# A change to a kernel

A Trainium2 kernel in Tile for eight cores. Each change is traced through the code before it is run; then its result is given, and at the end why.

## The inputs

From the reference program:

~~~python
kernel_name = 'mk_seq_preln_d1_jaxref_r8_046dd5'
~~~

The reference program's inputs, by name, type and shape, before any split over the cores:

~~~text
L0_attn_hidden_states: bfloat16 [8, 512, 256]
L0_attn_q_w: bfloat16 [2048, 256]
L0_attn_q_b: bfloat16 [2048]
L0_attn_k_w: bfloat16 [2048, 256]
L0_attn_k_b: bfloat16 [2048]
L0_attn_v_w: bfloat16 [2048, 256]
L0_attn_v_b: bfloat16 [2048]
L0_attn_a_w: bfloat16 [16, 256]
L0_attn_a_b: bfloat16 [16]
L0_attn_b_w: bfloat16 [16, 256]
L0_attn_b_b: bfloat16 [16]
L0_attn_og_w: bfloat16 [2048, 256]
L0_attn_o_w: bfloat16 [256, 2048]
L0_attn_o_b: bfloat16 [256]
L0_ffn_w_fc: bfloat16 [640, 256]
L0_ffn_w_proj: bfloat16 [256, 640]
~~~

## The kernel

This version passes the check below.

~~~python
import concourse.bass as bass
import concourse.tile as tile
from concourse import mybir
from concourse.masks import make_identity
F32 = mybir.dt.float32
BF16 = mybir.dt.bfloat16
AF = mybir.ActivationFunctionType
ALU = mybir.AluOpType
NH, D, H, L = 16, 128, 256, 512
NT = L // 128
HF = 640
NF = HF // 128
BLOCKS = [(0, 2), (2, 1), (3, 1)]
NB = len(BLOCKS)
LN_EPS = 1e-5
NORM_EPS2 = float(D) * 1e-24
def input_shard_spec():
    return {"L0_attn_hidden_states": (("core_a", "core_b", "hbm"), None, None)}
def kernel(tc, ins, outs):
    nc = tc.nc
    x_d = ins["L0_attn_hidden_states"][0]
    out_d = outs[0]
    import contextlib
    with contextlib.ExitStack() as es:
        cst = es.enter_context(tc.sbuf_pool(name="cst", bufs=1))
        wk = es.enter_context(tc.sbuf_pool(name="wk", bufs=4))
        ps = es.enter_context(tc.psum_pool(name="ps", bufs=6))
        psy = es.enter_context(tc.psum_pool(name="psy", bufs=2))
        dr = es.enter_context(tc.tile_pool(name="dr", bufs=1, space=bass.MemoryType.DRAM))
        def mm(shape, dtype=F32, name="mm"):
            return ps.tile(shape, dtype, tag="mm", name=name)
        ET = mybir.EngineType
        es.enter_context(tc.manual_schedule(engines={ET.PE, ET.Activation, ET.DVE, ET.Pool}))
        xt = cst.tile([128, NT, H], BF16, name="xt")
        xv = x_d.rearrange("(t p) f -> p t f", p=128)
        nc.sync.dma_start(out=xt[:, 0:2, :], in_=xv[:, 0:2, :])
        nc.scalar.dma_start(out=xt[:, 2:4, :], in_=xv[:, 2:4, :])
        qkb_row = cst.tile([32, D], BF16, name="qkb_row")
        nc.scalar.dma_start(out=qkb_row[0:16, :], in_=ins["L0_attn_q_b"][:].rearrange("(h d) -> h d", d=D))
        nc.scalar.dma_start(out=qkb_row[16:32, :], in_=ins["L0_attn_k_b"][:].rearrange("(h d) -> h d", d=D))
        wT = {}
        for nm in ("q", "k", "v", "og"):
            wT[nm] = cst.tile([128, 2, NH * D], BF16, name=f"w{nm}T")
        bwT = cst.tile([128, 2, NH], BF16, name="bwT")
        owT = cst.tile([128, NH, H], BF16, name="owT")
        fcT = cst.tile([128, 2, HF], BF16, name="fcT")
        pjT = cst.tile([128, NF, H], BF16, name="pjT")
        vb = cst.tile([128, NH * D], BF16, name="vb")
        ob = cst.tile([128, H], BF16, name="ob")
        bb = cst.tile([128, NH], BF16, name="bb")
        def wload(nm, g):
            sl = slice(g * 512, (g + 1) * 512)
            nc.sync.dma_start_transpose(out=wT[nm][:, :, sl], in_=ins[f"L0_attn_{nm}_w"][sl, :])
        wload("q", 0)
        wload("k", 0)
        nc.sync.dma_start_transpose(out=bwT[:], in_=ins["L0_attn_b_w"][:, :])
        nc.sync.dma_start(out=bb[:], in_=ins["L0_attn_b_b"][:].partition_broadcast(128))
        for g in range(1, 4):
            wload("q", g)
            wload("k", g)
        wload("v", 0)
        wload("og", 0)
        nc.sync.dma_start(out=vb[:], in_=ins["L0_attn_v_b"][:].partition_broadcast(128))
        nc.sync.dma_start_transpose(out=owT[:], in_=ins["L0_attn_o_w"][:, :])
        nc.sync.dma_start_transpose(out=fcT[:], in_=ins["L0_ffn_w_fc"][:, :])
        nc.sync.dma_start_transpose(out=pjT[:], in_=ins["L0_ffn_w_proj"][:, :])
        for g in range(1, 4):
            wload("og", g)
            wload("v", g)
        nc.sync.dma_start(out=ob[:], in_=ins["L0_attn_o_b"][:].partition_broadcast(128))
        wz = cst.tile([128, 512], BF16, name="wz")
        nc.vector.memset(wz[:], 0.0)
        eps_t = cst.tile([128, 1], F32, name="eps_t")
        nc.vector.memset(eps_t[:], LN_EPS)
        ones_c = cst.tile([128, 1], BF16, name="ones_c")
        nc.vector.memset(ones_c[:], 1.0)
        ones_f = cst.tile([128, 128], F32, name="ones_f")
        nc.vector.memset(ones_f[:], 1.0)
        dummy = cst.tile([128, 1], F32, name="dummy")
        nc.scalar.activation(dummy[:], eps_t[:], AF.Sqrt)
        ident = cst.tile([128, 128], BF16, name="ident")
        make_identity(nc, ident[:])
        mask = cst.tile([128, 128], BF16, name="mask")
        nc.gpsimd.memset(mask[:], 1.0)
        nc.gpsimd.affine_select(out=mask[:], in_=mask[:], compare_op=ALU.is_ge, fill=0.0, base=0,
                                pattern=[[1, 128]], channel_multiplier=-1)
        nc.gpsimd.memset(mask[0:64, 64:128], 0.0)
        wps = mm([128, 512], name="warm")
        def warm(n, cols=512):
            for _ in range(n):
                nc.tensor.matmul(wps[:, 0:cols], lhsT=wz[:, 0:128], rhs=wz[:, 0:cols], start=True, stop=True)
        warm(10)
        I32 = mybir.dt.int32
        def rsqrt_steps(eng, w, y, n, nm):
            ti = wk.tile([128, n], I32, name=f"nt{nm}", bufs=2)
            a = wk.tile([128, n], F32, name=f"na{nm}", bufs=2)
            eng.tensor_scalar(ti[:], w.bitcast(I32), 1, None, ALU.arith_shift_right)
            yield
            eng.tensor_scalar(y.bitcast(I32), ti[:], -1.0, 1597463007.0, ALU.mult, ALU.add)
            yield
            for _ in range(3):
                eng.tensor_tensor(a[:], y, y, ALU.mult)
                yield
                eng.scalar_tensor_tensor(a[:], a[:], -0.5, w, ALU.mult, ALU.mult)
                yield
                eng.scalar_tensor_tensor(y, a[:], 1.5, y, ALU.add, ALU.mult)
                yield
        def normalize(eng, dst, src, mean, rs):
            if eng == "act":
                nb = wk.tile([128, 1], F32, name="nb")
                nc.vector.scalar_tensor_tensor(nb[:], mean, -1.0, rs, ALU.mult, ALU.mult)
                nc.scalar.activation(dst, src, AF.Identity, scale=rs, bias=nb[:])
            else:
                eng.tensor_scalar(dst, src, mean, rs, ALU.subtract, ALU.mult)
        hsT = cst.tile([128, 2, L], BF16, name="hsT")
        mv1 = cst.tile([128, NT, 2], F32, name="mv1")
        rs1 = cst.tile([128, NT], F32, name="rs1")
        for half in range(2):
            for t in (2 * half, 2 * half + 1):
                st = wk.tile([128, 6], F32, name="st1")
                nc.vector.bn_stats(out=st[:], in_=xt[:, t, :])
                nc.vector.bn_aggr(out=mv1[:, t, :], in_=st[:])
            hl = slice(2 * half, 2 * half + 2)
            nc.scalar.activation(rs1[:, hl], mv1[:, hl, 1], AF.Sqrt, bias=eps_t[:])
        tps = []
        for half in range(2):
            hl = slice(2 * half, 2 * half + 2)
            nc.vector.reciprocal(rs1[:, hl], rs1[:, hl])
            for t in (2 * half, 2 * half + 1):
                hs = wk.tile([128, H], BF16, name="hs1")
                normalize("act" if t == 3 else nc.vector, hs[:], xt[:, t, :], mv1[:, t, 0:1], rs1[:, t:t + 1])
                tp = mm([128, 2, 128], BF16, name="tp1")
                for kb in range(2):
                    nc.tensor.transpose(tp[:, kb, :], hs[:, kb * 128:(kb + 1) * 128], ident[:])
                warm(1, 256)
                tps.append(tp)
        for t in (0, 1, 2, 3):
            dst = hsT[:, :, t * 128:(t + 1) * 128]
            if t == 3:
                nc.vector.tensor_copy(dst, tps[t][:])
            else:
                nc.scalar.copy(dst, tps[t][:])
        bps = mm([128, 32], BF16, name="bps")
        nc.tensor.transpose(bps[:], qkb_row[:], ident[0:32, 0:32])
        qkb = cst.tile([128, 32], F32, name="qkb")
        nc.vector.tensor_copy(qkb[:], bps[:])
        qT = cst.tile([128, NH, L], BF16, name="qT")
        kT = cst.tile([128, NH, L], BF16, name="kT")
        ssq = psy.tile([128, 2, 2, 8, NT], F32, name="ssq", tag="y")
        rn = cst.tile([128, 2, 2, 8, NT], F32, name="rn")
        rqd = dr.tile([64, 128], BF16, name="rqd")
        rqbc = cst.tile([128, NH * L], BF16, name="rqbc")
        sqs = {}
        K_ON_ACT = (4, 6, 7, 9, 11, 13, 15)
        Q_SQ_DVE = (3, 8, 13)
        def qk_proj(h):
            for j, (nm, dst) in enumerate((("q", qT), ("k", kT))):
                p = mm([128, L], name="qk")
                for kb in range(2):
                    nc.tensor.matmul(p[:], lhsT=wT[nm][:, kb, h * D:(h + 1) * D], rhs=hsT[:, kb, :],
                                     start=kb == 0, stop=kb == 1)
                bias = qkb[:, j * 16 + h:j * 16 + h + 1]
                if j == 1 and h not in K_ON_ACT:
                    nc.vector.tensor_scalar(dst[:, h, :], p[:], bias, None, ALU.add)
                else:
                    nc.scalar.activation(dst[:, h, :], p[:], AF.Identity, bias=bias)
                sq = wk.tile([128, L], BF16, name=f"sq{j}")
                eng = nc.gpsimd if j == 0 and h not in Q_SQ_DVE else nc.vector
                eng.tensor_tensor(sq[:], dst[:, h, :], dst[:, h, :], ALU.mult)
                sqs[h, j] = sq
        def qk_sums(h):
            for j in range(2):
                sq = sqs.pop((h, j))
                for t in range(NT):
                    nc.tensor.matmul(ssq[:, h // 8, j, h % 8, t:t + 1], lhsT=sq[:, t * 128:(t + 1) * 128],
                                     rhs=ones_c[:], start=True, stop=True)
        bz = cst.tile([128, NT, NH], F32, name="bz")
        beta = cst.tile([128, NH, NT], F32, name="beta")
        rkb = cst.tile([128, NH, NT], F32, name="rkb")
        def norm_steps(g):
            w = wk.tile([128, 64], F32, name="nw", bufs=2)
            nc.vector.tensor_scalar(w[:], ssq[:, g, :, :, :].rearrange("p a h t -> p (a h t)"), NORM_EPS2, None,
                                    ALU.max)
            yield
            y = rn[:, g, :, :, :].rearrange("p a h t -> p (a h t)")
            yield from rsqrt_steps(nc.vector, w[:], y, 64, "n")
            rqb = wk.tile([128, 32], BF16, name="rqb", bufs=2)
            nc.vector.tensor_copy(rqb[:], rn[:, g, 0, :, :].rearrange("p h t -> p (h t)"))
            yield
            rqp = mm([32, 128], BF16, name="rqp")
            nc.tensor.transpose(rqp[:], rqb[:], ident[:])
            nc.vector.tensor_tensor(rkb[:, g * 8:(g + 1) * 8, :], rn[:, g, 1, :, :],
                                    beta[:, g * 8:(g + 1) * 8, :], ALU.mult)
            yield
            rqs = wk.tile([32, 128], BF16, name="rqs", bufs=2)
            nc.vector.tensor_copy(rqs[:], rqp[:])
            nc.sync.dma_start(out=rqd[g * 32:(g + 1) * 32, :], in_=rqs[:])
            sl = slice(g * 8 * L, (g + 1) * 8 * L)
            src = rqd[g * 32:(g + 1) * 32, :].rearrange("a b -> (a b)")
            nc.sync.dma_start(out=rqbc[:, sl], in_=src.partition_broadcast(128))
            yield
        def beta_logits():
            bp = mm([128, NT, NH], name="bp")
            for t in range(NT):
                for kb in range(2):
                    nc.tensor.matmul(bp[:, t, :], lhsT=hsT[:, kb, t * 128:(t + 1) * 128], rhs=bwT[:, kb, :],
                                     start=kb == 0, stop=kb == 1)
            nc.vector.tensor_tensor(bz[:], bp[:], bb[:].unsqueeze(1).to_broadcast([128, NT, NH]), ALU.add)
        def betas():
            nc.scalar.activation(beta[:].rearrange("p h t -> p t h"), bz[:], AF.Softplus)
            nc.scalar.activation(dummy[:], eps_t[:], AF.Silu)
        tern = {}
        fsc = cst.tile([128, 1], F32, name="fsc")
        def tern_steps(w, nm):
            wf = w[:].rearrange("p a b -> p (a b)")
            n = wf.shape[1]
            C = n // 5
            ab = cst.tile([128, 5], F32, name=f"ab{nm}")
            for c in range(5):
                nc.vector.tensor_reduce(ab[:, c:c + 1], wf[:, c * C:(c + 1) * C], mybir.AxisListType.X, ALU.add,
                                        apply_absolute_value=True)
                yield
            p = mm([128, 5], name=f"abp{nm}")
            nc.tensor.matmul(p[:], lhsT=ones_f[:], rhs=ab[:], start=True, stop=True)
            s = cst.tile([128, 1], F32, name=f"abs{nm}")
            nc.vector.tensor_reduce(s[:], p[:], mybir.AxisListType.X, ALU.add)
            m = cst.tile([128, 1], F32, name=f"mean{nm}")
            nc.vector.tensor_scalar(m[:], s[:], 1.0 / (n * 128), 1e-5, ALU.mult, ALU.max)
            yield
            th = cst.tile([128, 2], F32, name=f"th{nm}")
            nc.vector.tensor_scalar(th[:, 0:1], m[:], 0.7, None, ALU.mult)
            nc.vector.tensor_scalar(th[:, 1:2], m[:], -0.7, None, ALU.mult)
            yield
            lo = cst.tile([128, n], BF16, name=f"lo{nm}")
            nc.vector.tensor_scalar(lo[:], wf, th[:, 1:2], None, ALU.is_lt)
            yield
            nc.vector.tensor_scalar(wf, wf, th[:, 0:1], None, ALU.is_gt)
            yield
            for c in range(5):
                cs = slice(c * C, (c + 1) * C)
                nc.gpsimd.tensor_tensor(wf[:, cs], wf[:, cs], lo[:, cs], ALU.subtract)
                yield
            tern[nm] = m
        def tern_all():
            yield from tern_steps(fcT, "fc")
            yield from tern_steps(pjT, "pj")
            nc.vector.tensor_tensor(fsc[:], tern["fc"][:], tern["fc"][:], ALU.mult)
            nc.vector.tensor_tensor(fsc[:], fsc[:], tern["pj"][:], ALU.mult)
            yield
        def pull(gens, n):
            while n and gens:
                try:
                    next(gens[0])
                    n -= 1
                except StopIteration:
                    gens.pop(0)
        side = []
        for h in range(NH + 2):
            if h < NH:
                qk_proj(h)
            if h >= 2:
                qk_sums(h - 2)
            if h == 1:
                beta_logits()
                betas()
            pull(side, 2)
            if h == 9:
                side.append(norm_steps(0))
        xo = cst.tile([128, NT, H], F32, name="xo")
        fin = cst.tile([128, NT, H], BF16, name="fin")
        hs2T = cst.tile([128, 2, L], BF16, name="hs2T")
        x1 = cst.tile([128, NT, H], F32, name="x1")
        items = [(b, h) for b in range(NB) for h in range(NH)]
        nk = len(items)
        vs, st2, ys = {}, {}, {}
        def v_piece(b, g, t):
            p = mm([128, 512], name="v")
            for kb in range(2):
                nc.tensor.matmul(p[:], lhsT=hsT[:, kb, t * 128:(t + 1) * 128],
                                 rhs=wT["v"][:, kb, g * 512:(g + 1) * 512], start=kb == 0, stop=kb == 1)
            v = wk.tile([128, 512], BF16, name="v_sb", bufs=8)
            nc.vector.tensor_tensor(v[:], p[:], vb[:, g * 512:(g + 1) * 512], ALU.add)
            vs[g, t] = v
        def stage_gs(k):
            b, h = items[k]
            t0, nt = BLOCKS[b]
            N = nt * 128
            gsp = mm([128, 2, N], name="gs")
            for kb in range(2):
                nc.tensor.matmul(gsp[:, 0, :], lhsT=wT["og"][:, kb, h * D:(h + 1) * D],
                                 rhs=hsT[:, kb, t0 * 128:t0 * 128 + N], start=kb == 0, stop=kb == 1)
            for i in range(nt):
                tsl = slice((t0 + i) * 128, (t0 + i + 1) * 128)
                nc.tensor.matmul(gsp[:, 1, i * 128:(i + 1) * 128], lhsT=kT[:, h, tsl], rhs=qT[:, h, tsl],
                                 start=True, stop=True)
            gs = wk.tile([128, N], BF16, name=f"gsb{nt}", bufs=6)
            nc.scalar.activation(gs[:], gsp[:, 0, :], AF.Silu)
            sc = wk.tile([128, nt, 128], BF16, name=f"sc{nt}", bufs=6)
            for i in range(nt):
                nc.scalar.activation(sc[:, i, :], gsp[:, 1, i * 128:(i + 1) * 128], AF.Copy,
                                     scale=rkb[:, h, t0 + i:t0 + i + 1])
            gr = wk.tile([128, N], BF16, name=f"gr{nt}", bufs=6)
            nc.gpsimd.tensor_tensor(gr[:], gs[:], rqbc[:, h * L + t0 * 128:h * L + t0 * 128 + N], ALU.mult)
            st2[k] = (sc, gr)
        def stage_pt(k):
            b, h = items[k]
            t0, nt = BLOCKS[b]
            sc, gr = st2[k]
            pt = wk.tile([128, nt, 128], BF16, name=f"pt{nt}", bufs=6)
            nc.vector.tensor_tensor(pt[:], sc[:], mask[:].unsqueeze(1).to_broadcast([128, nt, 128]), ALU.mult)
            st2[k] = (pt, gr)
        def stage_pv(k):
            b, h = items[k]
            t0, nt = BLOCKS[b]
            N = nt * 128
            pt, gr = st2[k]
            op = mm([128, N], name="o")
            for i in range(nt):
                nc.tensor.matmul(op[:, i * 128:(i + 1) * 128],
                                 lhsT=vs[h // 4, t0 + i][:, (h % 4) * D:(h % 4 + 1) * D],
                                 rhs=pt[:, i, :], start=True, stop=True)
            go = wk.tile([128, N], BF16, name=f"go{nt}", bufs=6)
            st2[k] = (op, gr, go)
        def stage_go(k):
            op, gr, go = st2[k]
            nc.vector.tensor_tensor(go[:], op[:], gr[:], ALU.mult)
        def stage_y(k):
            b, h = items[k]
            t0, nt = BLOCKS[b]
            go = st2.pop(k)[2]
            if h == 0:
                ys[b] = psy.tile([128, nt, H], F32, name="y", tag="y")
            for i in range(nt):
                nc.tensor.matmul(ys[b][:, i, :], lhsT=go[:, i * 128:(i + 1) * 128], rhs=owT[:, h, :],
                                 start=h == 0 and i == 0, stop=h == NH - 1, skip_group_check=True)
        every = [cst.tile([128, nt, 8, H], BF16, name=f"every{b}") for b, (t0, nt) in enumerate(BLOCKS)]
        def ffn_steps(b, last):
            t0, nt = BLOCKS[b]
            N = nt * 128
            for i in range(nt):
                nc.vector.tensor_tensor(x1[:, t0 + i, :], ys[b][:, i, :], xo[:, t0 + i, :], ALU.add)
                yield
            mv = wk.tile([128, nt, 2], F32, name="mv2", bufs=2)
            rs = wk.tile([128, nt], F32, name="rs2", bufs=2)
            for i in range(nt):
                st = wk.tile([128, 6], F32, name="st2", bufs=2)
                nc.vector.bn_stats(out=st[:], in_=x1[:, t0 + i, :])
                yield
                nc.vector.bn_aggr(out=mv[:, i, :], in_=st[:])
                yield
            if last:
                nc.scalar.activation(rs[:], mv[:, :, 1], AF.Sqrt, bias=eps_t[:])
                nc.vector.reciprocal(rs[:], rs[:])
            else:
                w = wk.tile([128, nt], F32, name="lw", bufs=2)
                nc.vector.tensor_scalar(w[:], mv[:, :, 1], LN_EPS, None, ALU.add)
                yield
                yield from rsqrt_steps(nc.vector, w[:], rs[:], nt, "l")
            for i in range(nt):
                t = t0 + i
                hs = wk.tile([128, H], BF16, name="hs2")
                normalize(nc.vector, hs[:], x1[:, t, :], mv[:, i, 0:1], rs[:, i:i + 1])
                yield
                tp = mm([128, 2, 128], BF16, name="tp2")
                for kb in range(2):
                    nc.tensor.transpose(tp[:, kb, :], hs[:, kb * 128:(kb + 1) * 128], ident[:])
                nc.vector.tensor_copy(hs2T[:, :, t * 128:(t + 1) * 128], tp[:])
                yield
            f = wk.tile([128, NF, N], BF16, name="f", bufs=2)
            for c in range(NF):
                fp = mm([128, N], name="fc")
                for kb in range(2):
                    nc.tensor.matmul(fp[:], lhsT=fcT[:, kb, c * 128:(c + 1) * 128],
                                     rhs=hs2T[:, kb, t0 * 128:t0 * 128 + N], start=kb == 0, stop=kb == 1)
                r = wk.tile([128, N], BF16, name="r")
                nc.scalar.activation(r[:], fp[:], AF.Relu)
                yield
                nc.vector.tensor_tensor(f[:, c, :], r[:], r[:], ALU.mult)
                yield
            for i in range(nt):
                t = t0 + i
                pp = mm([128, H], name="pj")
                for c in range(NF):
                    nc.tensor.matmul(pp[:], lhsT=f[:, c, i * 128:(i + 1) * 128], rhs=pjT[:, c, :],
                                     start=c == 0, stop=c == NF - 1)
                yield
                nc.vector.scalar_tensor_tensor(fin[:, t, :], pp[:], fsc[:], x1[:, t, :], ALU.mult, ALU.add)
                yield
            for i in range(nt):
                cc.remote_dma_broadcast_einops(every[b][:, i, :, :], fin[:, t0 + i, :], remote_sem=cc.sems[b],
                                               repeat="R p f -> S p R f")
            cc.wait_inc(cc.sems[b], 16 * nt, acquire=[every[b][:]])
            for i in range(nt):
                t = t0 + i
                nc.sync.dma_start(out=out_d[:, t * 128:(t + 1) * 128, :].rearrange("r p f -> p r f"),
                                  in_=every[b][:, i, :, :])
            yield
        vat = {}
        for b, (t0, nt) in enumerate(BLOCKS):
            for g in range(4):
                for i in range(nt):
                    vat.setdefault(b * NH + 4 * g - 4 + 2 * i, []).append((b, g, t0 + i))
        for k in sorted(k for k in vat if k < 0):
            for piece in vat[k]:
                v_piece(*piece)
            pull(side, 2)
        for k in range(3):
            stage_gs(k)
            pull(side, 3)
            if k >= 1:
                stage_pt(k - 1)
        side.append(norm_steps(1))
        side.append(tern_all())
        nc.gpsimd.tensor_tensor(xo[:], xt[:], ob[:].unsqueeze(1).to_broadcast([128, NT, H]), ALU.add)
        with tc.collective(replica_groups=[list(range(8))], shared_outs=[e[:] for e in every], sems=NB) as cc:
            YL = 1
            for k in range(nk + YL):
                if k < nk:
                    stage_pv(k)
                if k + 3 < nk:
                    stage_gs(k + 3)
                if k >= YL:
                    stage_y(k - YL)
                    b, h = items[k - YL]
                    if h == NH - 1 and b < NB - 1:
                        side.append(ffn_steps(b, False))
                if k + 2 < nk:
                    stage_pt(k + 2)
                pull(side, 1)
                if k < nk:
                    stage_go(k)
                for piece in vat.get(k, ()):
                    v_piece(*piece)
                pull(side, 2)
                if k == nk - 2:
                    nc.scalar.activation(dummy[:], eps_t[:], AF.Sqrt)
            pull(side, 10000)
            side.append(ffn_steps(NB - 1, True))
            pull(side, 10000)
~~~

## The check

Each version is built for the chip and then run in the instruction-level simulator with its race detector on. The run must end, and the outputs must be finite and agree with the reference within bounds. A version can fail by a data race, a semaphore race, a deadlock, NaN or inf, wrong values, a read of memory that it has not written, or a refusal by the build. The simulator fills memory that was never written with NaN and refuses most reads of bytes that still belong to an earlier tile. Tile gives a tile its slot at its first write; tiles of one tag take their slots in the order in which the code first writes them, while other ready work may be reordered; a deadlock over slots is found when the kernel is built.

## Change 1, to the kernel above

~~~diff
--- before.py
+++ after.py
@@ -10,7 +10,7 @@
 NT = L // 128
 HF = 640
 NF = HF // 128
-BLOCKS = [(0, 2), (2, 1), (3, 1)]
+BLOCKS = [(0, 2), (2, 2)]
 NB = len(BLOCKS)
 LN_EPS = 1e-5
 NORM_EPS2 = float(D) * 1e-24
@@ -24,13 +24,13 @@
     with contextlib.ExitStack() as es:
         cst = es.enter_context(tc.sbuf_pool(name="cst", bufs=1))
         wk = es.enter_context(tc.sbuf_pool(name="wk", bufs=4))
-        ps = es.enter_context(tc.psum_pool(name="ps", bufs=6))
+        ps = es.enter_context(tc.psum_pool(name="ps", bufs=3))
         psy = es.enter_context(tc.psum_pool(name="psy", bufs=2))
         dr = es.enter_context(tc.tile_pool(name="dr", bufs=1, space=bass.MemoryType.DRAM))
         def mm(shape, dtype=F32, name="mm"):
             return ps.tile(shape, dtype, tag="mm", name=name)
         ET = mybir.EngineType
-        es.enter_context(tc.manual_schedule(engines={ET.PE, ET.Activation, ET.DVE, ET.Pool}))
+        es.enter_context(tc.manual_schedule(engines={ET.PE, ET.Activation, ET.DVE, ET.Pool, ET.SP}))
         xt = cst.tile([128, NT, H], BF16, name="xt")
         xv = x_d.rearrange("(t p) f -> p t f", p=128)
         nc.sync.dma_start(out=xt[:, 0:2, :], in_=xv[:, 0:2, :])
@@ -51,9 +51,13 @@
         def wload(nm, g):
             sl = slice(g * 512, (g + 1) * 512)
             nc.sync.dma_start_transpose(out=wT[nm][:, :, sl], in_=ins[f"L0_attn_{nm}_w"][sl, :])
+        def wrest(nm):
+            dst, src = {"ow": (owT, "L0_attn_o_w"), "fc": (fcT, "L0_ffn_w_fc"), "pj": (pjT, "L0_ffn_w_proj"),
+                        "bw": (bwT, "L0_attn_b_w")}[nm]
+            nc.sync.dma_start_transpose(out=dst[:], in_=ins[src][:, :])
         wload("q", 0)
         wload("k", 0)
-        nc.sync.dma_start_transpose(out=bwT[:], in_=ins["L0_attn_b_w"][:, :])
+        wrest("bw")
         nc.sync.dma_start(out=bb[:], in_=ins["L0_attn_b_b"][:].partition_broadcast(128))
         for g in range(1, 4):
             wload("q", g)
@@ -61,13 +65,10 @@
         wload("v", 0)
         wload("og", 0)
         nc.sync.dma_start(out=vb[:], in_=ins["L0_attn_v_b"][:].partition_broadcast(128))
-        nc.sync.dma_start_transpose(out=owT[:], in_=ins["L0_attn_o_w"][:, :])
-        nc.sync.dma_start_transpose(out=fcT[:], in_=ins["L0_ffn_w_fc"][:, :])
-        nc.sync.dma_start_transpose(out=pjT[:], in_=ins["L0_ffn_w_proj"][:, :])
-        for g in range(1, 4):
-            wload("og", g)
-            wload("v", g)
         nc.sync.dma_start(out=ob[:], in_=ins["L0_attn_o_b"][:].partition_broadcast(128))
+        late = [lambda: wrest("ow"), lambda: (wload("og", 1), wload("v", 1), wrest("fc")),
+                lambda: (wrest("pj"), wload("og", 2), wload("v", 2)),
+                lambda: (wload("og", 3), wload("v", 3))]
         wz = cst.tile([128, 512], BF16, name="wz")
         nc.vector.memset(wz[:], 0.0)
         eps_t = cst.tile([128, 1], F32, name="eps_t")
@@ -80,11 +81,12 @@
         nc.scalar.activation(dummy[:], eps_t[:], AF.Sqrt)
         ident = cst.tile([128, 128], BF16, name="ident")
         make_identity(nc, ident[:])
-        mask = cst.tile([128, 128], BF16, name="mask")
+        mask = cst.tile([128, 64], BF16, name="mask")
         nc.gpsimd.memset(mask[:], 1.0)
-        nc.gpsimd.affine_select(out=mask[:], in_=mask[:], compare_op=ALU.is_ge, fill=0.0, base=0,
-                                pattern=[[1, 128]], channel_multiplier=-1)
-        nc.gpsimd.memset(mask[0:64, 64:128], 0.0)
+        for c in range(2):
+            half = mask[c * 64:(c + 1) * 64, :]
+            nc.gpsimd.affine_select(out=half, in_=half, compare_op=ALU.is_ge, fill=0.0, base=0,
+                                    pattern=[[1, 64]], channel_multiplier=-1)
         wps = mm([128, 512], name="warm")
         def warm(n, cols=512):
             for _ in range(n):
@@ -146,58 +148,67 @@
         nc.vector.tensor_copy(qkb[:], bps[:])
         qT = cst.tile([128, NH, L], BF16, name="qT")
         kT = cst.tile([128, NH, L], BF16, name="kT")
-        ssq = psy.tile([128, 2, 2, 8, NT], F32, name="ssq", tag="y")
-        rn = cst.tile([128, 2, 2, 8, NT], F32, name="rn")
+        ssq = psy.tile([128, 4, 2, 4, NT], F32, name="ssq", tag="y")
+        rn = cst.tile([128, 4, 2, 4, NT], F32, name="rn")
         rqd = dr.tile([64, 128], BF16, name="rqd")
-        rqbc = cst.tile([128, NH * L], BF16, name="rqbc")
+        rqbc = cst.tile([128, NH, L], BF16, name="rqbc")
         sqs = {}
-        K_ON_ACT = (4, 6, 7, 9, 11, 13, 15)
-        Q_SQ_DVE = (3, 8, 13)
+        K_ON_DVE = (0, 1, 2, 3, 5, 8, 11, 14)
+        Q_SQ_DVE = (4, 7, 9, 12, 15)
+        def qk_banks(h):
+            if h % 3 == 0:
+                t = ps.tile([128, 2, 512], F32, tag="op", name="qk2", bufs=1)
+                return t[:, 0, :], t[:, 1, :]
+            if h % 3 == 1:
+                return mm([128, L], name="qk")[:], mm([128, L], name="qk")[:]
+            return mm([128, L], name="qk")[:], ps.tile([128, L], F32, tag="S", name="qks", bufs=1)[:]
         def qk_proj(h):
-            for j, (nm, dst) in enumerate((("q", qT), ("k", kT))):
-                p = mm([128, L], name="qk")
+            for j, (nm, dst, p) in enumerate(zip("qk", (qT, kT), qk_banks(h))):
                 for kb in range(2):
-                    nc.tensor.matmul(p[:], lhsT=wT[nm][:, kb, h * D:(h + 1) * D], rhs=hsT[:, kb, :],
+                    nc.tensor.matmul(p, lhsT=wT[nm][:, kb, h * D:(h + 1) * D], rhs=hsT[:, kb, :],
                                      start=kb == 0, stop=kb == 1)
                 bias = qkb[:, j * 16 + h:j * 16 + h + 1]
-                if j == 1 and h not in K_ON_ACT:
-                    nc.vector.tensor_scalar(dst[:, h, :], p[:], bias, None, ALU.add)
+                if j == 1 and h in K_ON_DVE:
+                    nc.vector.tensor_scalar(dst[:, h, :], p, bias, None, ALU.add)
                 else:
-                    nc.scalar.activation(dst[:, h, :], p[:], AF.Identity, bias=bias)
+                    nc.scalar.activation(dst[:, h, :], p, AF.Identity, bias=bias)
+            for j in range(2):
+                dst = (qT, kT)[j]
                 sq = wk.tile([128, L], BF16, name=f"sq{j}")
                 eng = nc.gpsimd if j == 0 and h not in Q_SQ_DVE else nc.vector
                 eng.tensor_tensor(sq[:], dst[:, h, :], dst[:, h, :], ALU.mult)
                 sqs[h, j] = sq
         def qk_sums(h):
-            for j in range(2):
+            for j in (1, 0):
                 sq = sqs.pop((h, j))
                 for t in range(NT):
-                    nc.tensor.matmul(ssq[:, h // 8, j, h % 8, t:t + 1], lhsT=sq[:, t * 128:(t + 1) * 128],
+                    nc.tensor.matmul(ssq[:, h // 4, j, h % 4, t:t + 1], lhsT=sq[:, t * 128:(t + 1) * 128],
                                      rhs=ones_c[:], start=True, stop=True)
         bz = cst.tile([128, NT, NH], F32, name="bz")
         beta = cst.tile([128, NH, NT], F32, name="beta")
         rkb = cst.tile([128, NH, NT], F32, name="rkb")
         def norm_steps(g):
-            w = wk.tile([128, 64], F32, name="nw", bufs=2)
+            w = wk.tile([128, 32], F32, name="nw", bufs=2)
             nc.vector.tensor_scalar(w[:], ssq[:, g, :, :, :].rearrange("p a h t -> p (a h t)"), NORM_EPS2, None,
                                     ALU.max)
             yield
             y = rn[:, g, :, :, :].rearrange("p a h t -> p (a h t)")
-            yield from rsqrt_steps(nc.vector, w[:], y, 64, "n")
-            rqb = wk.tile([128, 32], BF16, name="rqb", bufs=2)
+            yield from rsqrt_steps(nc.vector, w[:], y, 32, "n")
+            rqb = wk.tile([128, 16], BF16, name="rqb", bufs=2)
             nc.vector.tensor_copy(rqb[:], rn[:, g, 0, :, :].rearrange("p h t -> p (h t)"))
-            yield
-            rqp = mm([32, 128], BF16, name="rqp")
+            nc.vector.tensor_tensor(rkb[:, g * 4:(g + 1) * 4, :], rn[:, g, 1, :, :],
+                                    beta[:, g * 4:(g + 1) * 4, :], ALU.mult)
+            yield 2
+            rqp = mm([16, 128], BF16, name="rqp")
             nc.tensor.transpose(rqp[:], rqb[:], ident[:])
-            nc.vector.tensor_tensor(rkb[:, g * 8:(g + 1) * 8, :], rn[:, g, 1, :, :],
-                                    beta[:, g * 8:(g + 1) * 8, :], ALU.mult)
-            yield
-            rqs = wk.tile([32, 128], BF16, name="rqs", bufs=2)
+            yield 2
+            rqs = wk.tile([16, 128], BF16, name="rqs", bufs=2)
             nc.vector.tensor_copy(rqs[:], rqp[:])
-            nc.sync.dma_start(out=rqd[g * 32:(g + 1) * 32, :], in_=rqs[:])
-            sl = slice(g * 8 * L, (g + 1) * 8 * L)
-            src = rqd[g * 32:(g + 1) * 32, :].rearrange("a b -> (a b)")
-            nc.sync.dma_start(out=rqbc[:, sl], in_=src.partition_broadcast(128))
+            nc.sync.dma_start(out=rqd[g * 16:(g + 1) * 16, :], in_=rqs[:])
+            src = rqd[g * 16:(g + 1) * 16, :].rearrange("a b -> (a b)")
+            nc.sync.dma_start(out=rqbc[:, g * 4:(g + 1) * 4, :].rearrange("p h l -> p (h l)"),
+                              in_=src.partition_broadcast(128))
+            late.pop(0)()
             yield
         def beta_logits():
             bp = mm([128, NT, NH], name="bp")
@@ -215,15 +226,19 @@
             wf = w[:].rearrange("p a b -> p (a b)")
             n = wf.shape[1]
             C = n // 5
-            ab = cst.tile([128, 5], F32, name=f"ab{nm}")
-            for c in range(5):
-                nc.vector.tensor_reduce(ab[:, c:c + 1], wf[:, c * C:(c + 1) * C], mybir.AxisListType.X, ALU.add,
-                                        apply_absolute_value=True)
-                yield
-            p = mm([128, 5], name=f"abp{nm}")
+            lo = cst.tile([128, n], BF16, name=f"lo{nm}")
+            ab = cst.tile([128, 4], F32, name=f"ab{nm}")
+            for c in range(4):
+                cs = slice(c * n // 4, (c + 1) * n // 4)
+                nc.scalar.activation(lo[:, cs], wf[:, cs], AF.Abs, accum_out=ab[:, c:c + 1])
+                yield
+            yield 2
+            p = mm([128, 4], name=f"abp{nm}")
             nc.tensor.matmul(p[:], lhsT=ones_f[:], rhs=ab[:], start=True, stop=True)
+            yield 2
             s = cst.tile([128, 1], F32, name=f"abs{nm}")
             nc.vector.tensor_reduce(s[:], p[:], mybir.AxisListType.X, ALU.add)
+            yield
             m = cst.tile([128, 1], F32, name=f"mean{nm}")
             nc.vector.tensor_scalar(m[:], s[:], 1.0 / (n * 128), 1e-5, ALU.mult, ALU.max)
             yield
@@ -231,7 +246,6 @@
             nc.vector.tensor_scalar(th[:, 0:1], m[:], 0.7, None, ALU.mult)
             nc.vector.tensor_scalar(th[:, 1:2], m[:], -0.7, None, ALU.mult)
             yield
-            lo = cst.tile([128, n], BF16, name=f"lo{nm}")
             nc.vector.tensor_scalar(lo[:], wf, th[:, 1:2], None, ALU.is_lt)
             yield
             nc.vector.tensor_scalar(wf, wf, th[:, 0:1], None, ALU.is_gt)
@@ -247,193 +261,245 @@
             nc.vector.tensor_tensor(fsc[:], tern["fc"][:], tern["fc"][:], ALU.mult)
             nc.vector.tensor_tensor(fsc[:], fsc[:], tern["pj"][:], ALU.mult)
             yield
-        def pull(gens, n):
-            while n and gens:
-                try:
-                    next(gens[0])
-                    n -= 1
-                except StopIteration:
-                    gens.pop(0)
         side = []
-        for h in range(NH + 2):
-            if h < NH:
-                qk_proj(h)
-            if h >= 2:
-                qk_sums(h - 2)
-            if h == 1:
-                beta_logits()
-                betas()
-            pull(side, 2)
-            if h == 9:
-                side.append(norm_steps(0))
+        def pull(n):
+            for _ in range(n):
+                for one in list(side):
+                    if one[1]:
+                        one[1] -= 1
+                        continue
+                    try:
+                        one[1] = next(one[0]) or 0
+                        break
+                    except StopIteration:
+                        side.remove(one)
+        def add(gen):
+            side.append([gen, 0])
         xo = cst.tile([128, NT, H], F32, name="xo")
         fin = cst.tile([128, NT, H], BF16, name="fin")
         hs2T = cst.tile([128, 2, L], BF16, name="hs2T")
         x1 = cst.tile([128, NT, H], F32, name="x1")
-        items = [(b, h) for b in range(NB) for h in range(NH)]
-        nk = len(items)
-        vs, st2, ys = {}, {}, {}
-        def v_piece(b, g, t):
+        items = [(b, g) for b in range(NB) for g in range(4)]
+        nj = len(items)
+        vs, mrs, scs, pts, gss, ops, gos, ys = {}, {}, {}, {}, {}, {}, {}, {}
+        def v_piece(J, i):
+            b, g = items[J]
+            t = BLOCKS[b][0] + i
             p = mm([128, 512], name="v")
             for kb in range(2):
                 nc.tensor.matmul(p[:], lhsT=hsT[:, kb, t * 128:(t + 1) * 128],
                                  rhs=wT["v"][:, kb, g * 512:(g + 1) * 512], start=kb == 0, stop=kb == 1)
-            v = wk.tile([128, 512], BF16, name="v_sb", bufs=8)
+            v = wk.tile([128, 512], BF16, name="v_sb", bufs=4)
             nc.vector.tensor_tensor(v[:], p[:], vb[:, g * 512:(g + 1) * 512], ALU.add)
-            vs[g, t] = v
-        def stage_gs(k):
-            b, h = items[k]
-            t0, nt = BLOCKS[b]
+            vs[J, i] = v
+        def mr(J):
+            b, g = items[J]
+            t0 = BLOCKS[b][0]
+            m = wk.tile([128, 4, 2, 64], BF16, name="mr", bufs=3)
+            for t in range(2):
+                nc.gpsimd.tensor_tensor(
+                    m[:, :, t, :], mask[:].unsqueeze(1).to_broadcast([128, 4, 64]),
+                    rkb[:, g * 4:g * 4 + 4, t0 + t].unsqueeze(2).to_broadcast([128, 4, 64]), ALU.mult)
+            mrs[J] = m
+        def stage_s(J):
+            b, g = items[J]
+            t0 = BLOCKS[b][0]
+            sp = ps.tile([128, 4, 2, 64], F32, tag="S", name="S", bufs=1)
+            for hh in range(4):
+                for t in range(2):
+                    for c in range(2):
+                        tk = slice((t0 + t) * 128 + c * 64, (t0 + t) * 128 + c * 64 + 64)
+                        nc.tensor.matmul(sp[c * 64:(c + 1) * 64, hh, t, :], lhsT=kT[:, g * 4 + hh, tk],
+                                         rhs=qT[:, g * 4 + hh, tk], start=True, stop=True, skip_group_check=True)
+            sc = wk.tile([128, 512], BF16, name="sc", bufs=2)
+            nc.scalar.copy(sc[:], sp[:].rearrange("p h t i -> p (h t i)"))
+            scs[J] = sc
+        def stage_pt(J):
+            pt = wk.tile([128, 4, 2, 64], BF16, name="pt", bufs=2)
+            nc.vector.tensor_tensor(pt[:].rearrange("p h t i -> p (h t i)"), scs.pop(J)[:],
+                                    mrs.pop(J)[:].rearrange("p h t i -> p (h t i)"), ALU.mult)
+            pts[J] = pt
+        def stage_pv(J):
+            pt = pts.pop(J)
+            op = ps.tile([128, 2, 4, 2, 64], F32, tag="op", name="op", bufs=1)
+            for hh in range(4):
+                for t in range(2):
+                    for c in range(2):
+                        nc.tensor.matmul(op[:, c, hh, t, :],
+                                         lhsT=vs[J, t][c * 64:(c + 1) * 64, hh * D:(hh + 1) * D],
+                                         rhs=pt[c * 64:(c + 1) * 64, hh, t, :], start=True, stop=True,
+                                         skip_group_check=True)
+            ops[J] = op
+        def stage_og(J, pr, eng):
+            b, g = items[J]
+            t0 = BLOCKS[b][0]
+            p = mm([128, 2, 256], name="og")
+            h0 = g * 4 + pr * 2
+            for hh in range(2):
+                for kb in range(2):
+                    nc.tensor.matmul(p[:, hh, :], lhsT=wT["og"][:, kb, (h0 + hh) * D:(h0 + hh + 1) * D],
+                                     rhs=hsT[:, kb, t0 * 128:t0 * 128 + 256], start=kb == 0, stop=kb == 1)
+            gs = wk.tile([128, 2, 256], BF16, name="gs", bufs=2)
+            nc.scalar.activation(gs[:], p[:], AF.Silu)
+            gss[J, pr] = gs
+        def stage_gr(J, pr, eng):
+            b, g = items[J]
+            t0 = BLOCKS[b][0]
+            h0 = g * 4 + pr * 2
+            gr = wk.tile([128, 2, 256], BF16, name="gr", bufs=4)
+            eng.tensor_tensor(gr[:], gss[J, pr][:], rqbc[:, h0:h0 + 2, t0 * 128:t0 * 128 + 256], ALU.mult)
+            gss[J, pr] = gr
+        def stage_go(J, pr):
+            go = wk.tile([128, 4, 2, 64], BF16, name="go", bufs=4)
+            src = ops[J][:, :, pr * 2:pr * 2 + 2, :, :].rearrange("p c h t i -> p (h t) c i")
+            gr = gss.pop((J, pr))[:].rearrange("p h (t c i) -> p (h t) c i", t=2, c=2)
+            nc.vector.tensor_tensor(go[:], src, gr, ALU.mult)
+            gos[J, pr] = go
+        def stage_y(J, pr):
+            b, g = items[J]
+            go = gos.pop((J, pr))
+            if g == 0 and pr == 0:
+                ys[b] = psy.tile([128, 2, H], F32, name="y", tag="y")
+            for hh in range(2):
+                h = g * 4 + pr * 2 + hh
+                for t in range(2):
+                    nc.tensor.matmul(ys[b][:, t, :], lhsT=go[:, hh * 2 + t, :, :].rearrange("p c i -> p (c i)"),
+                                     rhs=owT[:, h, :], start=h == 0 and t == 0, stop=h == NH - 1,
+                                     skip_group_check=True)
+        every = [cst.tile([128, nt, 8, H], BF16, name=f"every{b}") for b, (t0, nt) in enumerate(BLOCKS)]
+        def xo_steps():
+            for t in range(NT):
+                nc.gpsimd.tensor_tensor(xo[:, t, :], xt[:, t, :], ob[:], ALU.add)
+                yield
+        def send(b, i):
+            t = BLOCKS[b][0] + i
+            cc.remote_dma_broadcast_einops(every[b][:, i, :, :], fin[:, t, :], remote_sem=cc.sems[t],
+                                           repeat="R p f -> S p R f")
+            cc.wait_inc(cc.sems[t], 16, acquire=[every[b][:, i, :, :]])
+            nc.sync.dma_start(out=out_d[:, t * 128:(t + 1) * 128, :].rearrange("r p f -> p r f"),
+                              in_=every[b][:, i, :, :])
+        def ffn_steps(b, tiles, last):
+            t0 = BLOCKS[b][0]
+            nt = len(tiles)
             N = nt * 128
-            gsp = mm([128, 2, N], name="gs")
-            for kb in range(2):
-                nc.tensor.matmul(gsp[:, 0, :], lhsT=wT["og"][:, kb, h * D:(h + 1) * D],
-                                 rhs=hsT[:, kb, t0 * 128:t0 * 128 + N], start=kb == 0, stop=kb == 1)
-            for i in range(nt):
-                tsl = slice((t0 + i) * 128, (t0 + i + 1) * 128)
-                nc.tensor.matmul(gsp[:, 1, i * 128:(i + 1) * 128], lhsT=kT[:, h, tsl], rhs=qT[:, h, tsl],
-                                 start=True, stop=True)
-            gs = wk.tile([128, N], BF16, name=f"gsb{nt}", bufs=6)
-            nc.scalar.activation(gs[:], gsp[:, 0, :], AF.Silu)
-            sc = wk.tile([128, nt, 128], BF16, name=f"sc{nt}", bufs=6)
-            for i in range(nt):
-                nc.scalar.activation(sc[:, i, :], gsp[:, 1, i * 128:(i + 1) * 128], AF.Copy,
-                                     scale=rkb[:, h, t0 + i:t0 + i + 1])
-            gr = wk.tile([128, N], BF16, name=f"gr{nt}", bufs=6)
-            nc.gpsimd.tensor_tensor(gr[:], gs[:], rqbc[:, h * L + t0 * 128:h * L + t0 * 128 + N], ALU.mult)
-            st2[k] = (sc, gr)
-        def stage_pt(k):
-            b, h = items[k]
-            t0, nt = BLOCKS[b]
-            sc, gr = st2[k]
-            pt = wk.tile([128, nt, 128], BF16, name=f"pt{nt}", bufs=6)
-            nc.vector.tensor_tensor(pt[:], sc[:], mask[:].unsqueeze(1).to_broadcast([128, nt, 128]), ALU.mult)
-            st2[k] = (pt, gr)
-        def stage_pv(k):
-            b, h = items[k]
-            t0, nt = BLOCKS[b]
-            N = nt * 128
-            pt, gr = st2[k]
-            op = mm([128, N], name="o")
-            for i in range(nt):
-                nc.tensor.matmul(op[:, i * 128:(i + 1) * 128],
-                                 lhsT=vs[h // 4, t0 + i][:, (h % 4) * D:(h % 4 + 1) * D],
-                                 rhs=pt[:, i, :], start=True, stop=True)
-            go = wk.tile([128, N], BF16, name=f"go{nt}", bufs=6)
-            st2[k] = (op, gr, go)
-        def stage_go(k):
-            op, gr, go = st2[k]
-            nc.vector.tensor_tensor(go[:], op[:], gr[:], ALU.mult)
-        def stage_y(k):
-            b, h = items[k]
-            t0, nt = BLOCKS[b]
-            go = st2.pop(k)[2]
-            if h == 0:
-                ys[b] = psy.tile([128, nt, H], F32, name="y", tag="y")
-            for i in range(nt):
-                nc.tensor.matmul(ys[b][:, i, :], lhsT=go[:, i * 128:(i + 1) * 128], rhs=owT[:, h, :],
-                                 start=h == 0 and i == 0, stop=h == NH - 1, skip_group_check=True)
-        every = [cst.tile([128, nt, 8, H], BF16, name=f"every{b}") for b, (t0, nt) in enumerate(BLOCKS)]
-        def ffn_steps(b, last):
-            t0, nt = BLOCKS[b]
-            N = nt * 128
-            for i in range(nt):
-                nc.vector.tensor_tensor(x1[:, t0 + i, :], ys[b][:, i, :], xo[:, t0 + i, :], ALU.add)
-                yield
+            c0 = (t0 + tiles[0]) * 128
             mv = wk.tile([128, nt, 2], F32, name="mv2", bufs=2)
             rs = wk.tile([128, nt], F32, name="rs2", bufs=2)
-            for i in range(nt):
+            for n, i in enumerate(tiles):
+                t = t0 + i
+                nc.vector.tensor_tensor(x1[:, t, :], ys[b][:, i, :], xo[:, t, :], ALU.add)
+                yield
                 st = wk.tile([128, 6], F32, name="st2", bufs=2)
-                nc.vector.bn_stats(out=st[:], in_=x1[:, t0 + i, :])
-                yield
-                nc.vector.bn_aggr(out=mv[:, i, :], in_=st[:])
+                nc.vector.bn_stats(out=st[:], in_=x1[:, t, :])
+                yield
+                nc.vector.bn_aggr(out=mv[:, n, :], in_=st[:])
                 yield
             if last:
                 nc.scalar.activation(rs[:], mv[:, :, 1], AF.Sqrt, bias=eps_t[:])
+                yield
                 nc.vector.reciprocal(rs[:], rs[:])
+                yield
             else:
                 w = wk.tile([128, nt], F32, name="lw", bufs=2)
                 nc.vector.tensor_scalar(w[:], mv[:, :, 1], LN_EPS, None, ALU.add)
                 yield
                 yield from rsqrt_steps(nc.vector, w[:], rs[:], nt, "l")
-            for i in range(nt):
+            for n, i in enumerate(tiles):
                 t = t0 + i
                 hs = wk.tile([128, H], BF16, name="hs2")
-                normalize(nc.vector, hs[:], x1[:, t, :], mv[:, i, 0:1], rs[:, i:i + 1])
-                yield
+                normalize(nc.vector, hs[:], x1[:, t, :], mv[:, n, 0:1], rs[:, n:n + 1])
+                yield 2
                 tp = mm([128, 2, 128], BF16, name="tp2")
                 for kb in range(2):
                     nc.tensor.transpose(tp[:, kb, :], hs[:, kb * 128:(kb + 1) * 128], ident[:])
-                nc.vector.tensor_copy(hs2T[:, :, t * 128:(t + 1) * 128], tp[:])
-                yield
+                yield 1
+                nc.scalar.copy(hs2T[:, :, t * 128:(t + 1) * 128], tp[:])
+                yield
+            yield 2
             f = wk.tile([128, NF, N], BF16, name="f", bufs=2)
             for c in range(NF):
                 fp = mm([128, N], name="fc")
                 for kb in range(2):
                     nc.tensor.matmul(fp[:], lhsT=fcT[:, kb, c * 128:(c + 1) * 128],
-                                     rhs=hs2T[:, kb, t0 * 128:t0 * 128 + N], start=kb == 0, stop=kb == 1)
+                                     rhs=hs2T[:, kb, c0:c0 + N], start=kb == 0, stop=kb == 1)
                 r = wk.tile([128, N], BF16, name="r")
                 nc.scalar.activation(r[:], fp[:], AF.Relu)
                 yield
                 nc.vector.tensor_tensor(f[:, c, :], r[:], r[:], ALU.mult)
                 yield
-            for i in range(nt):
+            yield 2
+            for n, i in enumerate(tiles):
                 t = t0 + i
                 pp = mm([128, H], name="pj")
                 for c in range(NF):
-                    nc.tensor.matmul(pp[:], lhsT=f[:, c, i * 128:(i + 1) * 128], rhs=pjT[:, c, :],
+                    nc.tensor.matmul(pp[:], lhsT=f[:, c, n * 128:(n + 1) * 128], rhs=pjT[:, c, :],
                                      start=c == 0, stop=c == NF - 1)
-                yield
+                yield 1
                 nc.vector.scalar_tensor_tensor(fin[:, t, :], pp[:], fsc[:], x1[:, t, :], ALU.mult, ALU.add)
-                yield
-            for i in range(nt):
-                cc.remote_dma_broadcast_einops(every[b][:, i, :, :], fin[:, t0 + i, :], remote_sem=cc.sems[b],
-                                               repeat="R p f -> S p R f")
-            cc.wait_inc(cc.sems[b], 16 * nt, acquire=[every[b][:]])
-            for i in range(nt):
-                t = t0 + i
-                nc.sync.dma_start(out=out_d[:, t * 128:(t + 1) * 128, :].rearrange("r p f -> p r f"),
-                                  in_=every[b][:, i, :, :])
-            yield
-        vat = {}
-        for b, (t0, nt) in enumerate(BLOCKS):
-            for g in range(4):
-                for i in range(nt):
-                    vat.setdefault(b * NH + 4 * g - 4 + 2 * i, []).append((b, g, t0 + i))
-        for k in sorted(k for k in vat if k < 0):
-            for piece in vat[k]:
-                v_piece(*piece)
-            pull(side, 2)
-        for k in range(3):
-            stage_gs(k)
-            pull(side, 3)
-            if k >= 1:
-                stage_pt(k - 1)
-        side.append(norm_steps(1))
-        side.append(tern_all())
-        nc.gpsimd.tensor_tensor(xo[:], xt[:], ob[:].unsqueeze(1).to_broadcast([128, NT, H]), ALU.add)
-        with tc.collective(replica_groups=[list(range(8))], shared_outs=[e[:] for e in every], sems=NB) as cc:
-            YL = 1
-            for k in range(nk + YL):
-                if k < nk:
-                    stage_pv(k)
-                if k + 3 < nk:
-                    stage_gs(k + 3)
-                if k >= YL:
-                    stage_y(k - YL)
-                    b, h = items[k - YL]
-                    if h == NH - 1 and b < NB - 1:
-                        side.append(ffn_steps(b, False))
-                if k + 2 < nk:
-                    stage_pt(k + 2)
-                pull(side, 1)
-                if k < nk:
-                    stage_go(k)
-                for piece in vat.get(k, ()):
-                    v_piece(*piece)
-                pull(side, 2)
-                if k == nk - 2:
-                    nc.scalar.activation(dummy[:], eps_t[:], AF.Sqrt)
-            pull(side, 10000)
-            side.append(ffn_steps(NB - 1, True))
-            pull(side, 10000)
+                send(b, i)
+                yield
+        for h in range(NH + 2):
+            if h < NH:
+                qk_proj(h)
+            pull(3)
+            if h >= 2:
+                qk_sums(h - 2)
+                if (h - 2) % 4 == 3:
+                    add(norm_steps((h - 2) // 4))
+            if h == 1:
+                beta_logits()
+                betas()
+            if h == NH - 4:
+                mr(0)
+            if h == NH - 3:
+                v_piece(0, 0)
+            if h == NH - 2:
+                v_piece(0, 1)
+            if h == NH - 1:
+                stage_og(0, 0, nc.gpsimd)
+                mr(1)
+            pull(3)
+        stage_s(0)
+        stage_gr(0, 0, nc.gpsimd)
+        stage_og(0, 1, nc.vector)
+        stage_pt(0)
+        stage_gr(0, 1, nc.vector)
+        add(xo_steps())
+        add(tern_all())
+        for J in range(nj):
+            more = J + 1 < nj
+            if more:
+                stage_s(J + 1)
+            stage_pv(J)
+            stage_go(J, 0)
+            pull(2)
+            stage_go(J, 1)
+            if more:
+                stage_og(J + 1, 0, nc.gpsimd)
+                stage_gr(J + 1, 0, nc.gpsimd)
+                v_piece(J + 1, 0)
+                pull(3)
+                stage_pt(J + 1)
+            stage_y(J, 0)
+            pull(3)
+            if more:
+                v_piece(J + 1, 1)
+                pull(2)
+                stage_og(J + 1, 1, nc.vector)
+                stage_gr(J + 1, 1, nc.vector)
+            else:
+                nc.scalar.activation(dummy[:], eps_t[:], AF.Sqrt)
+            if J + 2 < nj:
+                mr(J + 2)
+            pull(3)
+            stage_y(J, 1)
+            pull(3)
+            if J == 3:
+                assert not late
+                cc = es.enter_context(tc.collective(replica_groups=[list(range(8))],
+                                                    shared_outs=[e[:] for e in every], sems=NT))
+                add(ffn_steps(0, (0, 1), False))
+        pull(10000)
+        add(ffn_steps(1, (0,), True))
+        add(ffn_steps(1, (1,), True))
+        pull(10000)
~~~

### Trace

1. Hunks in order.
   - `BLOCKS` becomes two pairs of tiles. `ps` tag `mm` goes from 6 to 3 slots, with new tags `op` and `S` at `bufs=1`. SP joins the manual schedule.
   - Late weight loads move into `late`, popped by `norm_steps`.
   - `mask` becomes `[128, 64]`, with one `affine_select` per half.
   - `qk_banks` spreads q/k over three tags. `ssq` and `rn` are regrouped by four heads, and `rqbc` is 3-D.
   - `tern_steps` sums on ScalarE through `accum_out`.
   - `pull` gets skip counts. Attention is rewritten per group of four heads in 64-token chunks.
   - The FFN runs over tile lists, `send` uses one semaphore per tile, and the collective is entered at `J == 3`.

2. PSUM banks. `mm` takes 3. `op` is 2×512 fp32 = 4096 B, 2 banks; `qk2` has the same size. `S` is 4×2×64 = 512 fp32, 1 bank. `psy` takes 2. The sum is 8 of 8, and no matmul output crosses a bank: `op[:, c, ...]` puts c=0 in the first and c=1 in the second. It fits exactly.

3. Do three `mm` slots deadlock in the prologue? `wps` stays live until the `warm(1, 256)` after tile 3, and four `tp1` tiles are written before the copy loop is coded. So `wps`, tp0 and tp1 fill the slots, and tp2 needs tp0 released by `nc.scalar.copy(dst, tps[t][:])`. ScalarE before that copy holds two Sqrts and the t=3 normalize, which needs `nb` from VectorE. VectorE before `nb` holds reciprocals and normalizes 0 to 2, none of which reads PSUM, and `hs1` has 4 slots. Nothing there waits for tp2 on PE. The copy runs, tp2 gets its slot, and tp3 takes tp1's. `bps` follows. No cycle.

4. Elsewhere, count `mm` tiles written whose last reader is not yet coded. `qk_proj`, `v_piece`, `stage_og` and `bp` consume at once (one live). `rqp` and the tern `p` live across `yield 2`; `tp2` and `pp` across one skip. The worst overlap is one main tile and two side tiles, 3. Code order is therefore itself a feasible order. `op` and `S`: qk2 at h=15 is read in `qk_proj(15)`, `qks` at h=14 likewise; each later `op` follows both `stage_go(J, ...)`, each later `S` follows the copy to `sc`. `ys[1]` reuses the `ssq` slot, whose last read is norm 3's first step.

5. Are late weights loaded before they are read? A norm generator needs 12 steps, then rqb/rkb at pull 13, 2 skips, the transpose at 16, 2 skips, and the DMAs plus `late.pop(0)()` at 19. Norm 0 is added at h=5: 3, 9, 15, then 19 in h=8, loading `ow`. Norm 1 (h=9) ends at h=12: og1, v1, fc. Norm 2 (h=13) ends at h=16: pj, og2, v2. Norm 3 (h=17) has 3 pulls, then J=0 gives 2+3+3+2+3+3 = 16, total 19: og3, v3 land at the end of J=0. The first group-3 reads are `stage_og(3, 0)` and `v_piece(3, 0)` at J=2. `assert not late` holds.

6. `rkb` and `rqbc`. `mr(0)` at h=12 follows norm 0's step 13 (h=7); `mr(1)` at h=15 follows h=11; `mr(2)` at J=0 follows h=15; `mr(3)` at J=1 follows J=0's thirteenth pull. `rqbc` group 3 is first read at J=2. All written first.

7. Is ternarisation complete before the FFN reads it? Each weight costs 16 steps and 4 skips, twice, plus one for `fsc`: 41 pulls. Norm 3's four skips let `xo_steps` issue all four. From J=1, 19+19+19 = 57 pulls precede `add(ffn_steps(0, ...))`, so tern ends early in J=3. `accum_out` fills `ab[:, c:c+1]` for c=0..3 in slices of 320 of 1280; `ab` is fp32 and unset before. The Trainium skill describes the accumulator output as the sum along the free dim, so no earlier value of `ab` is needed. `lo` is fully rewritten by `is_lt`.

8. Row and column tiles. `stage_s` writes M=64 outputs at partitions 0 and 64 of one bank with K=128: column tiles, which the Trainium skill's PSUM page allows in one bank. Start partitions 0 and 64 are legal.

9. Layout. `S` partition c*64+j is key token j of chunk c, matching `rkb[:, h, t]`. `go` is (h t), c, i; the `op` view has strides 64, 512, 1 and `gr` 128, 64, 1: three free dims each. `lhsT=go[:, hh*2+t]` gives 128 tokens in order. `stage_y` sets `start` only for h=0, t=0; that clears the bank's bits, so t=1's first matmul overwrites. Chunked causal masking equals the old mask with its zeroed corner and per-tile diagonal.

10. Mask on partitions 64 to 127: is the channel counted from the slice? If absolute, `i - p` is negative throughout and the second half becomes zero. The Trainium skill does not say for this instruction. With counting from the slice start, both halves are `i >= j`. Left as residual risk.

11. Slots in `wk`: `gs` 2, `gr` 4, `go` 4, `v_sb` 4, `mr` 3, `pt` 2, each next write coded after the reader of the tile it replaces. SBUF has ample room since `v_sb` and others shrank.

12. Collective. One broadcast earned 16 before (`16 * nt` for nt), now `16` on its own `cc.sems[t]`, with `sems=NT` = 4, t = 0..3. The acquire covers exactly the slice that is stored. `cc` exists before any `send`; the exit stack closes it ahead of the schedule and pools. All transposes are issued earlier, and SP order has each wait behind its producers' loads.

13. Nothing followed to a failure. The riskiest new access is tp2's slot, closed by `nc.scalar.copy(dst, tps[t][:])`; the half-mask convention stays open. The version is expected to pass, wrong values being the likeliest alternative.

Verdict before the run: it passes the check (chance of passing: 77 in 100).

### Result

The version passed the check.

## Why change 1 passed

A near version read memory that it had not written, or went out of bounds:

~~~text
concourse.bass_interp.WorkerFailure: Worker process crashed during simulation: 1 (exit code 1), 2 (exit code 1), 3 (exit code 1), 4 (exit code 1), 5 (exit code 1), 6 (exit code 1), 7 (exit code 1), 8 (exit code 1)
Worker 1 raised RuntimeError: Attempt to read data for sbuf tensor ob_125 (id: 17) accessed memory that's uninitialized
(The other workers' errors are in this exception's `raised`, and on stderr.)
~~~

From that version to this one (the hunks that bear on the fault; one other is left out):

~~~diff
--- before.py
+++ after.py
@@ -66,8 +66,8 @@
         wload("og", 0)
         nc.sync.dma_start(out=vb[:], in_=ins["L0_attn_v_b"][:].partition_broadcast(128))
+        nc.sync.dma_start(out=ob[:], in_=ins["L0_attn_o_b"][:].partition_broadcast(128))
         late = [lambda: wrest("ow"), lambda: (wload("og", 1), wload("v", 1), wrest("fc")),
                 lambda: (wrest("pj"), wload("og", 2), wload("v", 2)),
-                lambda: (wload("og", 3), wload("v", 3),
-                         nc.sync.dma_start(out=ob[:], in_=ins["L0_attn_o_b"][:].partition_broadcast(128)))]
+                lambda: (wload("og", 3), wload("v", 3))]
         wz = cst.tile([128, 512], BF16, name="wz")
         nc.vector.memset(wz[:], 0.0)
~~~

The version holds because every operand is coded as written before its first reader. The place that the near version got wrong is `ob`. `xo_steps` is added before the J loop and takes its turns whenever `norm_steps(3)` skips.

`norm_steps(3)` has had 3 pulls when the loop begins. Its 13th pull ends in `yield 2`, so pulls 14 and 15 go to `xo_steps`. Pull 16 codes the transpose and yields 2, so pulls 17 and 18 go to `xo_steps` too. Pull 19, the last of J=0, runs the fourth `late.pop(0)()`.

In the near version the `ob` load sat in that fourth entry. All four `nc.gpsimd.tensor_tensor(xo[:, t, :], xt[:, t, :], ob[:], ALU.add)` were thus coded before any write of `ob`, and Tile had no earlier write to wait for. Its message names `ob_125` as uninitialized. Here `nc.sync.dma_start(out=ob[:], ...)` stands ahead of `late = [`, so each read depends on it.

The rule comes from the message and the code order. The one other hunk is left out of the diff above, and its effect alone is not run.

On a chip. No chip run of this version is shown, and a pass in the simulator leaves that open.

The trace in hindsight. The forecast was right. Step 5's count of 19 pulls for `norm_steps(3)` and step 7's "`xo_steps` issue all four" hold the deciding order, but no step asked who writes `ob` before those reads.

Step 7 is false in "19+19+19 = 57 pulls" and "tern ends early in J=3". `nj` is 8, so `more` holds at J=3 too: J=1, J=2 and J=3 give 2+3+3+2+3+3 = 16 each, so 48. The 41st is the ninth of J=3's 16, in its second `pull(2)`: the margin is 7, not 16. The conclusion that ternarisation precedes the FFN stands.

Three smaller slips change no conclusion. Step 6 puts group 3's `rkb` write at "J=0's thirteenth pull"; it is the thirteenth pull of `norm_steps(3)`, which is J=0's tenth. Step 4's worst overlap of 3 is too high: a main tile is consumed within its own call, and two side tiles are never live together, so the most is 2. Step 3's "two Sqrts" leaves out the earlier one on `dummy`.

Step 10 rested on an unprinted convention; the pass settles it for the simulator: the second half-mask is not zeroed. The pass also settles step 3's slot question.

To carry over. When loads move into a list popped by a generator, and another generator runs in its skipped turns, count pulls to find which is coded first, the load or its reader; check this for every tile loaded there.
